# A change to a kernel

A Trainium2 kernel in raw Bass. Each change is traced through the code before it is run; then its result is given, and at the end why.

## The inputs

From the reference program:

~~~python
kernel_name = 'mk_gnn_resnorm_d2_gnn_r32_2c7373'
~~~

The reference program's inputs, by name, type and shape:

~~~text
x: float32 [3125, 256]
src: int32 [50000]
dst: int32 [50000]
edge_attr_3: float32 [50000, 3]
edge_weight: float32 [50000]
L0_gnn_Wn: float32 [3, 256, 256]
L0_gnn_bn: float32 [3, 256]
L0_gnn_Ws: float32 [3, 256, 256]
L0_gnn_bs: float32 [3, 256]
L1_gnn_W: float32 [256, 256]
L1_gnn_a_src: float32 [8, 32]
L1_gnn_a_dst: float32 [8, 32]
L1_gnn_edge_W: float32 [256, 3]
L1_gnn_edge_b: float32 [256]
L1_gnn_bias: float32 [256]
~~~

## The kernel

This version passes the check below. Parts that the changes do not touch are left out, as marked.

~~~python
from contextlib import ExitStack
import numpy as np
import concourse.bass as bass
from concourse import mybir
F32 = mybir.dt.float32
BF16 = mybir.dt.bfloat16
I32 = mybir.dt.int32
ALU = mybir.AluOpType
ACT = mybir.ActivationFunctionType
X = mybir.AxisListType.X
P = 128
SHIFT = 7
N = 3125
D = 256
E = 50000
HOPS = 3
HEADS = 8
HD = D // HEADS
EF = 3
NW = 26
HI = 32
USED = (N + P - 1) // P
EP = 125
EC = E // EP
U = 8
NC = 416
# ... lines 27 to 29 left out
HX = D + HEADS
NB = NC // 16
LAG = 2
BIG = 1.0e38
EPS = 1e-5
def build(nc, x, src, dst, edge_attr, edge_weight, Wn, bn, Ws, bs, W, a_src, a_dst, edge_W, edge_b, bias, out,
          debug=()):
    dbg = dict(debug)
    with ExitStack() as ctx:
        def sb(name, shape, dt=F32, where=ctx):
            return where.enter_context(nc.sbuf_tensor(name, shape, dt))
        def sem(name):
            return ctx.enter_context(nc.semaphore(name))
# ... lines 43 to 46 left out
        hh_dram = dram("gat_h", [NW * P, D])
# ... lines 48 to 50 left out
        identf = sb("identf", [P, P])
# ... lines 52 to 56 left out
        iota_b = sb("iota_b", [P, P], BF16)
        lane_i = sb("lane_i", [P, 1], I32)
# ... lines 59 to 70 stand in the diff
        dst_i = sb("dst_i", [P, EC], I32, sort)
        loads = sb("loads", [P, EC * (1 + EF)], F32, sort)
# ... lines 73 to 75 left out
        assert 4 * TERMS <= EC * (1 + EF)
        terms = loads[:, 0:4 * TERMS].rearrange("p (c n) -> p c n", c=4)
        rec = sb("rec", [P, EC, REC], F32, sort)
        key_f = sb("key_f", [P, EC + U], F32, sort)
        earlier = sb("earlier", [P, 2 * EP], F32, sort)
# ... lines 81 to 96 left out
        hist = sb("hist", [HI, P], F32, sort)
        table0 = sb("table0", [HI, P], F32, sort)
        table = sb("table", [HI, 2, P], F32, sort)
        small = sb("small", [HI, 8], F32, sort)
        small_i = sb("small_i", [HI, 2], I32, sort)
        started = sb("started", [HI, NC], F32, sort)
        rank = sb("rank", [P, U], F32, sort)
        pos_i = sb("pos_i", [P, 3, U], I32, sort)
# ... lines 105 to 110 stand in the diff
        lo_s = sb("lo_s", [P, NC + U])
        lo_si = sb("lo_si", [P, NC], I32)
        acc = sb("acc", [P, NW, HX])
        hcur = sb("hcur", [P, NW, D])
        x0 = sb("x0", [P, NW, HX])
        stg = sb("stg", [P, 2, 2 * D])
        stgT = sb("stgT", [P, 2, 2 * D])
        elu = sb("elu", [P, 2, 2 * D])
# ... lines 119 to 123 left out
        h_parts = [parts12[:, i * NW * HX:(i + 1) * NW * HX].rearrange("p (w d) -> p w d", w=NW) for i in range(2)]
# ... lines 125 to 130 left out
        stat = sb("stat", [P, NW, 4])
        s_sb = sb("s_sb", [P, NC, HEADS])
        dot = sb("dot", [P, NC, HEADS])
# ... lines 134 to 142 left out
        s_src = sb("s_src", [P, NW, HEADS])
        bank = [ctx.enter_context(nc.psum_tensor(f"bank{i}", [P, 512], F32)) for i in range(8)]
# ... lines 145 to 149 left out
        s_wT = sem("weight_stored")
        s_small = sem("small_weights_loaded")
# ... lines 152 to 158 left out
        s_d = sem("vector_step")
# ... lines 160 to 176 left out
        s_back = sem("records_read_back")
        s_lo = sem("los_ready")
# ... lines 179 to 184 stand in the diff
        s_x0z = sem("x_tail_cleared")
        s_clr = sem("acc_cleared")
# ... lines 187 to 189 left out
        s_add = sem("chunk_added")
# ... lines 191 to 195 left out
        s_z = sem("window_summed")
        s_stg = sem("window_staged")
        s_stT = sem("window_transposed")
        s_stTs = sem("window_transpose_stored")
        s_lin = sem("window_multiplied")
        s_ea = sem("elu_parts")
        s_em = sem("elu_exp_less_1")
        s_new = sem("window_done")
        s_hst = sem("h_stored")
        s_ln = sem("layer_norm_step")
        s_sq = sem("layer_norm_root")
# ... lines 207 to 225 left out
        s_out = sem("out_stored")
        s_dbg = sem("dbg")
        def nodes(t, cols=None):
            return t.rearrange("(w p) d -> p w d", p=P)
# ... lines 230 to 233 left out
        groups = EC // U
        def split(eng, parts, full, sem_, q):
            for i in range(3):
                nc.vector.tensor_copy(parts[i], full).then_inc(sem_, 1)
                eng.wait_ge(sem_, q + 2 * i + 1)
                if i < 2:
                    nc.vector.tensor_tensor(full, full, parts[i], ALU.subtract).then_inc(sem_, 1)
                    eng.wait_ge(sem_, q + 2 * i + 2)
# ... lines 242 to 250 stand in the diff
        sdeT = sde[:, :, :].rearrange("p (b c) h -> p b (c h)", b=NB)
# ... lines 252 to 254 left out
        def _(sp):
# ... lines 256 to 262 left out
            for k in range(HOPS):
                sp.dma_start(bias2[0:1, k, :], bn[k:k + 1, :]).then_inc(s_small, 16)
                sp.dma_start(bias2[1:2, k, :], bs[k:k + 1, :]).then_inc(s_small, 16)
# ... lines 266 to 275 stand in the diff
            sp.wait_ge(s_split, 11)
            for a in range(3):
                for b in range(3):
                    r0 = 4 * (3 * a + b)
                    sp.dma_start(ew36[r0:r0 + 4, :], ew_parts[:, b, :]).then_inc(s_small, 16)
            for m in range(2 * HOPS + 1):
# ... lines 282 to 284 left out
                sp.dma_start(wraw[:, :, :], mat.rearrange("(a p) k -> p a k", p=P)).then_inc(s_w, 16)
# ... lines 286 to 288 left out
            for k in range(2):
                sp.dma_start(recs[k][:, 0:NC, :], rows_dram[k].rearrange("(p c) k -> p c k", p=P)).then_inc(s_back, 16)
            sp.wait_ge(s_x0z, 2)
            for t in (x0, hcur):
                sp.dma_start(t[:, 0:FULLW, 0:D], x[0:FULLW * P, :].rearrange("(w p) d -> p w d", p=P)).then_inc(s_x, 16)
                sp.dma_start(t[0:N - FULLW * P, FULLW, 0:D], x[FULLW * P:N, :]).then_inc(s_x, 16)
            for k in range(HOPS - 1):
                with sp.Fori(0, NW // 2) as t:
# ... lines 297 to 305 stand in the diff
            sp.wait_ge(s_end, 16)
            sp.dma_start(eh[:, :, :, :].rearrange("h c b k -> h c (b k)"),
                         edge_dram.rearrange("(c h) k -> h c k", h=HEADS)).then_inc(s_end, 16)
            sp.wait_ge(s_al, AL_CARRY)
            sp.dma_start(carry_dram, eo[:, :, :, :].rearrange("h c b k -> h (c b k)")).then_inc(s_end, 16)
            sp.wait_ge(s_end, 48)
# ... lines 312 to 321 stand in the diff
            pool.memset(ones[:, :], 1.0).then_inc(s_lane, 1)
# ... lines 323 to 325 left out
            pool.affine_select(out=identf[:, :], in_=identf[:, :], compare_op=ALU.not_equal, fill=1.0, base=0,
# ... lines 327 to 346 left out
            def gather(p, t, table, ring, first):
                for j in range(U):
# ... lines 349 to 351 left out
                    if j % 4 == 0:
                        pool.wait_ge(s_idx, p * (2 * NC // U + 2) + 2 * t + j // 4 + 1)
                        pool.nop(nofuse=True)
                    o = gath[:, j, :] if ring is not None else gath[:, j, 0:HEADS]
                    pool.indirect_dma_start(
                        out=o, out_offset=None, in_=table,
                        in_offset=bass.IndirectOffsetOnAxis(ap=idx[:, j:j + 1], axis=0)).then_inc(s_g[j], 16)
            for k in range(HOPS):
                if k >= 1:
                    pool.wait_ge(s_hst, STORED * k)
# ... lines 362 to 371 stand in the diff
        @block.tensor
        def _(pe):
            pe.wait_ge(s_const, 4)
            for m in range(2 * HOPS + 1):
                pe.wait_ge(s_w, 16 * (m + 1))
                if m >= 2:
                    pe.wait_ge(s_wT, m - 1)
                for a in range(2):
# ... lines 380 to 385 stand in the diff
                    pe.wait_ge(s_oh, k * (groups + 1) + t + 2)
                    for j in range(0, U, 4):
                        i = pe.matmul(bank[0][:, :], ohhi[0:EP, bass.ds(t * U + j, 4), :].rearrange("p c k -> p (c k)"),
# ... lines 389 to 395 stand in the diff
                count(groups - 1, False, True).then_inc(s_hist, 1)
# ... lines 397 to 483 left out
            def transpose(k, w, s, cold):
                n = k * NW + w
                pe.wait_ge(s_stg, n + 1)
                if not cold:
                    pe.wait_ge(s_stTs, n - 1)
                for q in range(2):
                    i = pe.transpose(bank[4 + s][:, q * P:(q + 1) * P], stg[:, s, q * P:(q + 1) * P], identf[:, :])
                i.then_inc(s_stT, 1)
# ... lines 492 to 501 stand in the diff
                def pair(t, cold, last=False):
                    transpose(k, 2 * t + 1, 1, cold)
                    multiply(k, 2 * t, 0, cold)
                    if not last:
                        transpose(k, 2 * t + 2, 0, False)
                    multiply(k, 2 * t + 1, 1, cold)
                if k < HOPS:
                    pe.wait_ge(s_own, (k + 1) * NW)
                transpose(k, 0, 0, k == 0)
                pair(0, k == 0)
                with pe.Fori(1, NW // 2 - 1) as t:
                    pair(t, False)
                pair(NW // 2 - 1, False, True)
            pe.wait_ge(s_small, 16 * (2 * HOPS + 5 + 12))
# ... lines 516 to 551 left out
            def look_up(n, j, w, cold):
                pe.wait_ge(s_oneh, HOPS * NC + n + 1)
                if not cold:
                    pe.wait_ge(s_em, (HOPS - 1) * NW + n - 1)
                    pe.wait_ge(s_sde, n - 1)
                for i in range(3):
                    mm = pe.matmul(bank[6 + j % 2][:, 0:HX], onehotb[:, j % 4, :],
# ... lines 559 to 565 stand in the diff
                score(t, False)
            look_up(NC - 1, U - 1, windows(mybir.EngineType.PE, win_next, NC, 1)[0], False)
            pe.wait_ge(s_al, 4)
            for i in range(2 * NB):
# ... lines 570 to 572 left out
                pe.transpose(bank[i % 2][:, 0:P], a, identf[:, :]).then_inc(s_alT, 1)
            pe.wait_ge(s_ex, NB)
            for i in range(NB):
                if i >= 2:
                    pe.wait_ge(s_exs, i - 1)
                pe.transpose(bank[2 + i % 2][:, 0:P], alT[:, i, :], identf[:, :]).then_inc(s_exT, 1)
            def attend(t):
                for j in range(U):
# ... lines 581 to 584 left out
                    pe.wait_ge(s_add, n - 3)
                    pe.matmul(bank[4 + j % 4][:, 0:HX], onehot[:, j % 4, :], val[:, j % 4, :], start=True,
                              stop=True).then_inc(s_mm, 1)
            with pe.Fori(0, NC // U) as t:
                attend(t)
        @block.scalar
# ... lines 591 to 597 stand in the diff
                def stage(c, j):
                    nc.scalar.copy(kst[0:EP, j:j + 4], key_f[0:EP, bass.ds(c, 4)]).then_inc(s_kst, 1)
                stage(0, 0)
                stage(4, 4)
                def store_hiT(g, s):
                    act.wait_ge(s_hiT, g + 1)
                    nc.scalar.copy(ohhiT[:, 4 * s:4 * s + 4, :],
                                   bank[3 + s][0:HI, 0:4 * EP].rearrange("p (a e) -> p a e", a=4)).then_inc(s_hiTs, 1)
                def step(t, last=False):
                    for j in range(U):
                        if j % 4 == 2:
                            act.wait_ge(s_eq, 5 * (2 * (groups * k + t) + j // 4) + 4)
# ... lines 610 to 621 left out
            def hop(k, w):
                stage_idx(k, 2 * w + 1, 0)
                act.wait_ge(s_oT, k * NW + w) if not (k == 0 and isinstance(w, int)) else None
                act.nop(nofuse=True)
                h = hcur[:, bass.ds(w, 1), :].rearrange("p c d -> p (c d)")
                nc.scalar.copy(stg[:, 0, 0:D], h).then_inc(s_ostg, 1)
                stage_idx(k, 2 * w + 1, 1)
                act.wait_ge(s_oT, k * NW + w + 1)
                nc.scalar.copy(stgT[:, 0, 0:D], bank[4][:, 0:D]).then_inc(s_oTs, 1)
                stage_idx(k, 2 * w + 2, 0)
                act.wait_ge(s_oL, k * NW + w + 1)
                act.nop(nofuse=True)
                nc.scalar.copy(h, bank[6][:, 0:D]).then_inc(s_own, 1)
                stage_idx(k, 2 * w + 2, 1)
# ... lines 636 to 642 stand in the diff
                n = k * NW + w
                act.wait_ge(s_stT, n + 1)
                if not cold:
                    act.wait_ge(s_lin, n - 1)
                nc.scalar.copy(stgT[:, s, 0:D], bank[4 + s][:, 0:D]).then_inc(s_stTs, 1)
            def dense(k):
                def step(w, s, cold, more=2):
                    if more > 0:
                        store_T(k, w + 1, 1 - s, cold)
                    if more > 1:
                        stage(k, w + 2, s)
# ... lines 654 to 660 stand in the diff
                step(0, 0, k == 0)
                step(1, 1, False)
                with act.Fori(1, NW // 2 - 1) as t:
                    step(2 * t, 0, False)
                    step(2 * t + 1, 1, False)
                step(NW - 2, 0, False, 1)
                step(NW - 1, 1, False, 0)
            def stage_idx(p, t, h, first=False):
# ... lines 669 to 672 left out
                if p == HOPS and not first:
                    nc.scalar.copy(s_sb[:, bass.ds((t - 1) * U + 4 * h, 4), :],
                                   gath[:, 4 * h:4 * h + 4, 0:HEADS]).then_inc(s_ss, 1)
                r, col = (recs[0], 1) if p < HOPS else (recs[1], 0)
                nc.scalar.copy(idx[:, 4 * h:4 * h + 4],
                               r[:, bass.ds(t * U + 4 * h, 4), col].bitcast(I32)).then_inc(s_idx, 1)
            act.wait_ge(s_back, 32)
            act.wait_ge(s_lo7, 2)
            for k in range(HOPS + 1):
                if k < HOPS:
                    stage_idx(k, 0, 0, True)
                    stage_idx(k, 0, 1, True)
                    act.wait_ge(s_x, 64) if k == 0 else act.wait_ge(s_hst, STORED * k)
                    hop(k, 0)
                    with act.Fori(1, NW) as w:
# ... lines 688 to 696 stand in the diff
                for a in range(3):
                    i = nc.scalar.copy(fst[:, j:j + 4, 12 * a:12 * a + 12].rearrange("p c (b f) -> p c b f", b=3),
                                       e[:, :, 4 * a:4 * a + 4].unsqueeze(2).broadcast_to([P, 4, 3, 4]))
# ... lines 700 to 704 left out
            def keep_s_dst(n, j):
                act.wait_ge(s_hd_, n + 1)
                act.nop(nofuse=True)
                nc.scalar.copy(sde[:, bass.ds(n, 1), :].rearrange("p c h -> p (c h)"),
                               bank[6 + j % 2][:, D:HX]).then_inc(s_sde, 1)
            def store_features(g, s):
                act.wait_ge(s_eaT, g + 1)
                nc.scalar.copy(eaT[:, s, :], bank[s][0:36, 0:2 * P].bitcast(BF16)).then_inc(s_eaTs, 1)
# ... lines 713 to 742 left out
            def attend(t):
                for j in range(U):
                    n = t * U + j
                    act.wait_ge(s_mm, HOPS * NC + n - 3)
                    act.nop(nofuse=True)
                    nc.scalar.copy(val[:, j % 4, D:HX], s_sb[:, bass.ds(n, 1), :].rearrange("p c h -> p (c h)")
# ... lines 749 to 751 left out
            stage_idx(HOPS + 1, 0, 0)
            stage_idx(HOPS + 1, 0, 1)
# ... lines 754 to 760 stand in the diff
            v = nc.vector
            v.memset(zero_tile, 0.0).then_inc(s_fill, 1)
# ... lines 763 to 766 left out
            v.tensor_copy(identb[:, :], identf[:, :]).then_inc(s_const, 1)
            v.memset(key_f[0:EP, EC:EC + U], 0.0).then_inc(s_const, 1)
            v.tensor_reduce(fold[:, :], identf[:, :].rearrange("p (b i) -> p i b", i=HI), X, ALU.add).then_inc(s_const, 1)
            v.memset(earlier[0:EP, 0:EP], 1.0).then_inc(s_const, 1)
            v.tensor_copy(earlier[0:EP, EP:2 * EP], tri[0:EP, 0:EP]).then_inc(s_const, 1)
            dve.wait_ge(s_small, 16 * (2 * HOPS + 5))
# ... lines 773 to 778 stand in the diff
            v.tensor_copy(rec_i[0:EP, :, 1], dst_i[0:EP, :]).then_inc(s_rec, 1)
# ... lines 780 to 784 left out
            for k in range(2):
                key = (src_i, dst_i)[k]
                if k:
                    dve.wait_ge(s_upd, EC // 2)
                    dve.wait_ge(s_row, 2 * groups)
# ... lines 790 to 840 left out
                def ranks(pair, h, first):
                    t = 2 * pair + h
                    g = groups * k + t
                    for q in range(2):
# ... lines 845 to 848 left out
                        for j in range(4):
                            wide = (j % 2 + 1) * EP
# ... lines 851 to 869 left out
                    dve.wait_ge(s_d, 3 * g + 3)
                    if not first:
                        dve.wait_ge(s_scat[h], 16 * U * (groups // 2 * k + pair))
                    v.tensor_copy(leaving[0:EP, h, :, :], rec[0:EP, bass.ds(t * U, U), :]).then_inc(s_leave, 1)
                    v.scalar_tensor_tensor(out=place[0:EP, h, :], in0=pos_i[0:EP, 1, :], scalar=float(NC),
                                           in1=pos_i[0:EP, 2, :], op0=ALU.mult, op1=ALU.add).then_inc(s_pos, 1)
                ranks(0, 0, k == 0)
                ranks(0, 1, k == 0)
                with dve.Fori(1, groups // 2) as t:
                    ranks(t, 0, False)
                    ranks(t, 1, False)
            def los(k):
                dve.wait_ge(s_back, 32)
                ri = recs[k][:, 0:NC, :].bitcast(I32)
                q = 4 * k
                v.tensor_scalar(lo_si[:, :], ri[:, :, k], P - 1, None, ALU.bitwise_and).then_inc(s_lo, 1)
# ... lines 886 to 892 stand in the diff
                dve.wait_ge(s_lo, q + 4)
# ... lines 894 to 896 left out
            for k in range(2):
                v.memset(recs[k][:, NC:NC + U, :], 0.0).then_inc(s_lo7, 1)
            v.memset(x0[:, FULLW:NW, :], 0.0).then_inc(s_x0z, 1)
            v.memset(hcur[:, FULLW:NW, :], 0.0).then_inc(s_x0z, 1)
            los(0)
            def sum_chunks(k, t):
                row = win_late[0 if k < HOPS else 1]
# ... lines 904 to 907 left out
                for j in range(U):
                    n = k * NC + t * U + j
                    c = t * U + j
                    cold = isinstance(t, int) and k == 0
# ... lines 912 to 917 left out
                    else:
# ... lines 919 to 921 left out
                        v.tensor_tensor(val[:, j % 4, 0:D].rearrange("p (h d) -> p h d", h=HEADS),
                                        gath[:, j, :].rearrange("p (h d) -> p h d", h=HEADS),
                                        s_sb[:, bass.ds(c, 1), :].rearrange("p c h -> p (c h)").unsqueeze(2)
                                        .broadcast_to([P, HEADS, HD]), ALU.mult).then_inc(s_val, 1)
                    if not (isinstance(t, int) and j < LAG):
                        add(k, n - LAG, (j - LAG) % U, ws[j])
            def add(k, n, j, w):
                wide = D if k < HOPS else HX
                b = bank[j % 4] if k < HOPS else bank[4 + j % 4]
                dve.wait_ge(s_mm, n + 1)
                dve.wait_ge(s_add, n) if not (isinstance(n, int) and n == 0) else None
                a = acc[:, bass.ds(w, 1), 0:wide].rearrange("p c d -> p (c d)")
                v.tensor_tensor(a, a, b[:, 0:wide], ALU.add).then_inc(s_add, 1)
            def dense(k):
                def at(t, w):
                    return t[:, bass.ds(w, 1), 0:D].rearrange("p c d -> p (c d)")
# ... lines 938 to 946 stand in the diff
                def finish(w, s):
                    n = k * NW + w
                    if k == HOPS - 1:
                        dve.wait_ge(s_z, n + 1)
                        v.tensor_tensor(at(hcur, w), elu[:, s, 0:D], at(x0, w), ALU.add).then_inc(s_new, 1)
                        return
                    dve.wait_ge(s_ea, n + 1)
                    v.tensor_scalar(elu[:, s, D:2 * D], elu[:, s, D:2 * D], 1.0, -1.0, ALU.min, ALU.add).then_inc(s_em, 1)
# ... lines 955 to 965 stand in the diff
                finish(0, 0)
# ... lines 967 to 996 stand in the diff
                    dve.wait_ge(s_stg, NW * k)
# ... lines 998 to 1003 stand in the diff
                for n in range(LAG):
# ... lines 1005 to 1040 stand in the diff
                    cold = isinstance(t, int)
                    dve.wait_ge(s_lrow, n + 1)
                    if not (cold and j < 4):
# ... lines 1044 to 1046 left out
                    if not (cold and j < 2):
# ... lines 1048 to 1050 left out
            def multiply(n, j):
                dve.wait_ge(s_relu, n + 1)
                dve.wait_ge(s_sde, n + 1)
                v.tensor_tensor(prod[:, j % 4, :], encr[:, j % 4, :], bank[6 + j % 2][:, 0:D],
                                ALU.mult).then_inc(s_em, 1)
# ... lines 1056 to 1089 left out
            for b in range(NB):
                ins = v.tensor_tensor_scan(sdeT[:, b, :], brk3[:, b, 0:P], alT[:, b, :], -BIG, ALU.add, ALU.max)
# ... lines 1092 to 1097 left out
            for b in range(NB):
                ins = v.tensor_tensor_scan(dotT[:, b, ::-1], brk3[:, b, 1:P + 1][:, ::-1], sdeT[:, b, ::-1], -BIG,
# ... lines 1100 to 1104 left out
            for i in range(4):
                ins = v.tensor_copy(el[:, i, :].rearrange("h (b c) -> h c b", c=16), eh[:, :, :, i])
# ... lines 1107 to 1140 left out
            for b in range(NB):
                ins = v.tensor_tensor_scan(sdeT[:, b, :], brk3[:, b, 0:P], alT[:, b, :], cin[:, b, 0:1],
# ... lines 1143 to 1145 left out
            for b in range(NB):
                ins = v.tensor_tensor_scan(dotT[:, b, ::-1], brk3[:, b, 1:P + 1][:, ::-1], sdeT[:, b, ::-1],
# ... lines 1148 to 1155 left out
            v.tensor_copy(lo_s[:, 0:NC], lo_si[:, :]).then_inc(s_lo, 1)
            dve.wait_ge(s_lo, 21)
            v.scalar_tensor_tensor(out=lo_s[:, 0:NC], in0=lo_s[:, 0:NC], scalar=1.0, in1=recs[1][:, 0:NC, 3:4].bitcast(BF16)[:, :, 1],
                                   op0=ALU.add, op1=ALU.mult).then_inc(s_lo, 1)
            dve.wait_ge(s_lo, 22)
            v.tensor_scalar(lo_s[:, 0:NC], lo_s[:, 0:NC], -1.0, None, ALU.add).then_inc(s_lo, 1)
            dve.wait_ge(s_lo, 23)
            v.memset(acc[:, :, :], 0.0).then_inc(s_clr, 1)
# ... lines 1164 to 1166 left out
            with dve.Fori(1, NC // U) as t:
                sum_chunks(HOPS, t)
            ws = windows(mybir.EngineType.DVE, win_late[1], NC, LAG)
# ... lines 1170 to 1195 stand in the diff
    import concourse.bacc as bacc
    from concourse.bass_utils import run_bass_kernel_spmd
# ... lines 1198 to 1207 left out
~~~

## The check

Each version is built for the chip and then run in the instruction-level simulator with its race detector on. The run must end, and the outputs must be finite and agree with the reference within bounds. A version can fail by a data race, a semaphore race, a deadlock, NaN or inf, wrong values, a read of memory that it has not written, or a refusal by the build. The simulator fills memory that was never written with NaN and refuses most reads of bytes that still belong to an earlier tile. The race detector takes semaphore waits and drains, with what follows from them, as order. Queue order serves between TensorE's matmuls and transposes, except in the row-tile case below; on another engine it does not order a compute instruction's write after an earlier compute instruction's read, whatever the distance. It also counts as data races, when nothing orders them, two engines on one PSUM bank and 32-partition quadrant, reads included; two matmuls from different row tiles of one tiling mode into one bank and quadrant; and two Pool instructions in which different Q7 cores both read or both write the same 16 partitions, the cores being counted from each operand's start partition. A wait on an engine's compute instruction covers its earlier compute instructions. Most reads of SBUF or PSUM bytes last written under another tensor's name are refused, padding included.

## Change 1, to the kernel above

~~~diff
--- before.py
+++ after.py
@@ -59,12 +59,11 @@
         lane_f = sb("lane_f", [P, 1])
         win_late = [sb(f"win_{key}_late", [1, NC + U], I32) for key in ("src", "dst")]
         win_next = sb("win_dst_next", [1, NC + U], I32)
-        wT = sb("wT", [P, 2 * HOPS + 1, 2, D])
+        wT = sb("wT", [P, 2 * HOPS, 2, D])
+        w1T = sb("w1T", [P, 2, D + 2 * HEADS])
         bias6 = sb("bias6", [6, HOPS, D], BF16)
         ew36 = sb("ew36", [36, D], BF16)
         onesb = sb("onesb", [6, P], BF16)
-        asrc_b = sb("asrc_b", [P, D])
-        adst_b = sb("adst_b", [P, D])
         bias_b = sb("bias_b", [P, D])
         sort = ExitStack()
         src_i = sb("src_i", [P, EC], I32, sort)
@@ -105,6 +104,9 @@
         leaving = sb("leaving", [P, 2, U, REC], F32, sort)
         place = sb("place", [P, 2, U], I32, sort)
         wraw = sb("wraw", [P, 2, D], F32, sort)
+        a_cols = sb("a_cols", [P, 2, 2], F32, sort)
+        headmask = sb("headmask", [P, P // HD], F32, sort)
+        a_blocks = sb("a_blocks", [P, 2, 2 * HEADS], F32, sort)
         sort.close()
         recs = [sb("recs_src", [P, NC + 2 * U, REC]), sb("recs_dst", [P, NC + U, REC])]
         fst = sb("fst", [P, U, 40], BF16)
@@ -179,6 +181,20 @@
         s_x = sem("x_loaded")
         s_lo7 = sem("lo_in_records")
         s_split = sem("parts_split")
+        s_blk = sem("a_blocks_made")
+        s_wa = sem("a_columns_multiplied")
+        s_bn = sem("window_statistics")
+        s_nrm = sem("window_normalised")
+        s_p0 = sem("h_part_0_made")
+        s_kept = sem("h_kept")
+        s_p1 = sem("h_part_1_made")
+        s_r1 = sem("h_rest_of_part_0_made")
+        s_r2 = sem("h_rest_of_part_1_made")
+        s_p2 = sem("h_part_2_made")
+        s_bias = sem("bias_added")
+        s_div = sem("window_divided")
+        s_res = sem("residual_added")
+        s_fin = sem("output_window_done")
         s_kst = sem("keys_staged")
         s_fst = sem("records_staged")
         s_fsl = sem("lo_staged")
@@ -242,9 +258,10 @@
         def turn(k):
             return k if k < HOPS else k + 1
         FULLW = N // P
+        assert FULLW % 8 == 0 and FULLW * P < N
         zero_tile = ohlo[:, 0:NC * REC * 2 // P, :].bitcast(F32).rearrange("p a b -> p (a b)")
         STORED = 16 * NW // 2
-        LN_STEPS = 6
+        LN_STEPS = 3
         AL_ENDS = 6
         AL_CARRY = 17
         dotT = dot[:, :, :].rearrange("p (b c) h -> p b (c h)", b=NB)
@@ -266,10 +283,10 @@
             with nc.allow_non_contiguous_dma(reason="three short columns"):
                 sp.dma_start(ew4[0:EF, :], edge_W.rearrange("o k -> k o")).then_inc(s_small, 16)
             sp.dma_start(ew4[EF:EF + 1, :], edge_b.rearrange("(a o) -> a o", a=1)).then_inc(s_small, 16)
-            for t, v in ((asrc_b, a_src.rearrange("(a h) d -> a (h d)", a=1)),
-                         (adst_b, a_dst.rearrange("(a h) d -> a (h d)", a=1)),
-                         (bias_b, bias.rearrange("(a o) -> a o", a=1))):
-                sp.dma_start(t[:, :], v.broadcast_to([P, D])).then_inc(s_small, 16)
+            with nc.allow_non_contiguous_dma(reason="two short columns"):
+                for i, v in enumerate((a_dst, a_src)):
+                    sp.dma_start(a_cols[:, i, :], v.rearrange("(a h) d -> (h d) a", a=2)).then_inc(s_small, 16)
+            sp.dma_start(bias_b[:, :], bias.rearrange("(a o) -> a o", a=1).broadcast_to([P, D])).then_inc(s_small, 16)
             sp.wait_ge(s_split, 6)
             for a in range(3):
                 sp.dma_start(bias6[2 * a:2 * a + 2, :, :], b_parts[:, a, :, :]).then_inc(s_small, 16)
@@ -297,9 +314,11 @@
                     sp.wait_ge(s_new, NW * k + 2 * t + 2)
                     sp.dma_start(nodes(h_dram[k])[:, bass.ds(2 * t, 2), :],
                                  hcur[:, bass.ds(2 * t, 2), :]).then_inc(s_hst, 16)
-            sp.wait_ge(s_z, NW * (HOPS + 1))
-            sp.dma_start(nodes(hh_dram), x0[:, :, 0:D]).then_inc(s_hst, 16)
-            sp.wait_ge(s_ln, LN_STEPS + 2)
+            with sp.Fori(0, NW // 2) as t:
+                sp.wait_ge(s_kept, 2 * t + 2)
+                sp.dma_start(nodes(hh_dram)[:, bass.ds(2 * t, 2), :],
+                             x0[:, bass.ds(2 * t, 2), 0:D]).then_inc(s_hst, 16)
+            sp.wait_ge(s_kept, NW)
             sp.dma_start(nodes(ss_dram), s_src[:, :, :]).then_inc(s_hst, 16)
             sp.wait_ge(s_al, AL_ENDS)
             sp.dma_start(edge_dram, ends[:, :, :].rearrange("p b k -> p (b k)")).then_inc(s_end, 16)
@@ -312,10 +331,13 @@
             for c in range(16):
                 sp.dma_start(cin[c * HEADS:(c + 1) * HEADS, :, :].rearrange("p b k -> p (b k)"),
                              carry_dram[:, c * NB * 2:(c + 1) * NB * 2]).then_inc(s_end, 16)
-            sp.wait_ge(s_ln, 2 * LN_STEPS + 6)
-            sp.dma_start(out[0:FULLW * P, :].rearrange("(w p) d -> p w d", p=P), hcur[:, 0:FULLW, :]).then_inc(s_out, 16)
+            for i in range(FULLW // 8):
+                sp.wait_ge(s_fin, 8 * i + 8)
+                sp.dma_start(out[8 * i * P:(8 * i + 8) * P, :].rearrange("(w p) d -> p w d", p=P),
+                             hcur[:, 8 * i:8 * i + 8, :]).then_inc(s_out, 16)
+            sp.wait_ge(s_fin, FULLW + 1)
             sp.dma_start(out[FULLW * P:N, :], hcur[0:N - FULLW * P, FULLW, :]).then_inc(s_out, 16)
-            sp.wait_ge(s_out, 32)
+            sp.wait_ge(s_out, 16 * (FULLW // 8 + 1))
         @block.gpsimd
         def _(pool):
             pool.memset(identf[:, :], 0.0).then_inc(s_lane, 1)
@@ -362,10 +384,21 @@
                 gather(k, 0, x if k == 0 else h_dram[k - 1], k, k == 0)
                 with pool.Fori(1, NC // U) as t:
                     gather(k, t, x if k == 0 else h_dram[k - 1], k, False)
-            pool.wait_ge(s_hst, STORED * (HOPS - 1) + 32)
+            def part_2(w, s):
+                pool.wait_ge(s_r2, w + 1)
+                pool.nop(nofuse=True)
+                nc.gpsimd.tensor_copy(h_parts[2][:, bass.ds(w, 1), :].rearrange("p c d -> p (c d)"),
+                                      elu[:, s, 0:HX]).then_inc(s_p2, 1)
+            with pool.Fori(0, NW // 2) as t:
+                part_2(2 * t, 0)
+                part_2(2 * t + 1, 1)
+            pool.wait_ge(s_hst, STORED * HOPS + 16)
             pool.nop(nofuse=True)
             with pool.Fori(0, NC // U) as t:
                 gather(HOPS, t, ss_dram, None, False)
+            pool.wait_ge(s_stg, (HOPS + 1) * NW)
+            nc.gpsimd.tensor_tensor(hcur[:, :, :], hcur[:, :, :], bias_b[:, :].unsqueeze(1).broadcast_to([P, NW, D]),
+                                    ALU.add).then_inc(s_bias, 1)
             gather(HOPS + 1, 0, hh_dram, HOPS, False)
             with pool.Fori(1, NC // U) as t:
                 gather(HOPS + 1, t, hh_dram, HOPS, False)
@@ -380,6 +413,12 @@
                     for b in range(2):
                         i = pe.transpose(bank[m % 2][:, b * D + a * P:b * D + (a + 1) * P],
                                          wraw[:, a, b * P:(b + 1) * P], identf[:, :])
+                if m == 2 * HOPS:
+                    pe.wait_ge(s_blk, 6)
+                    for b in range(2):
+                        for a in range(2):
+                            i = pe.matmul(bank[2][:, 2 * HEADS * b:2 * HEADS * (b + 1)], wraw[:, a, b * P:(b + 1) * P],
+                                          a_blocks[:, a, :], start=a == 0, stop=a == 1)
                 i.then_inc(s_wT_pe, 1)
             for k in range(2):
                 def count(t, start, stop):
@@ -389,7 +428,7 @@
                                       ohlo[0:EP, bass.ds(t * U + j, 4), :].rearrange("p c k -> p (c k)"),
                                       start=start and j == 0, stop=stop and j == U - 4, skip_group_check=True)
                     return i
-                pe.wait_ge(s_wT, 2 * HOPS + 1)
+                pe.wait_ge(s_wT, 2 * HOPS + 2)
                 count(0, True, False)
                 with pe.Fori(1, groups - 1) as t:
                     count(t, False, False)
@@ -492,10 +531,13 @@
             def multiply(k, w, s, cold):
                 n = k * NW + w
                 pe.wait_ge(s_stTs, n + 1)
-                if not cold:
+                if k == HOPS and not (isinstance(w, int) and w < 2):
+                    pe.wait_ge(s_kept, w - 1)
+                elif not cold:
                     pe.wait_ge(s_z, n - 1)
+                wide, m = (D, wT[:, 2 * k]) if k < HOPS else (D + 2 * HEADS, w1T)
                 for q in range(2):
-                    i = pe.matmul(bank[6 + s][:, 0:D], stgT[:, s, q * P:(q + 1) * P], wT[:, 2 * k, q, :],
+                    i = pe.matmul(bank[6 + s][:, 0:wide], stgT[:, s, q * P:(q + 1) * P], m[:, q, :],
                                   start=q == 0, stop=q == 1)
                 i.then_inc(s_lin, 1)
             def dense(k):
@@ -559,7 +601,9 @@
                                    h_parts[i][:, bass.ds(w, 1), :].rearrange("p c k -> p (c k)"),
                                    start=i == 0, stop=i == 2)
                 mm.then_inc(s_hd_, 1)
-            pe.wait_ge(s_split, 22)
+            pe.wait_ge(s_kept, NW)
+            pe.wait_ge(s_p1, NW)
+            pe.wait_ge(s_p2, NW)
             transpose_features(0, 0)
             score(0, True)
             with pe.Fori(1, NC // U) as t:
@@ -591,7 +635,9 @@
         def _(act):
             for m in range(2 * HOPS + 1):
                 act.wait_ge(s_wT_pe, m + 1)
-                nc.scalar.copy(wT[:, m, :, :].rearrange("p a o -> p (a o)"), bank[m % 2][:, :]).then_inc(s_wT, 1)
+                o = wT[:, m, :, :] if m < 2 * HOPS else w1T[:, :, 0:D]
+                nc.scalar.copy(o, bank[m % 2][:, :].rearrange("p (a o) -> p a o", a=2)).then_inc(s_wT, 1)
+            nc.scalar.copy(w1T[:, :, D:], bank[2][:, 0:4 * HEADS].rearrange("p (a o) -> p a o", a=2)).then_inc(s_wT, 1)
             for k in range(2):
                 act.wait_ge(s_seed, k + 1)
                 nc.scalar.copy(table[:, 0, :], bank[2][0:HI, 0:P]).then_inc(s_tab, 1)
@@ -636,7 +682,9 @@
             def stage(k, w, s, cold=False):
                 if not cold:
                     act.wait_ge(s_stT, k * NW + w - 1)
-                    act.nop(nofuse=True)
+                if k == HOPS:
+                    act.wait_ge(s_nrm, w + 1)
+                act.nop(nofuse=True)
                 nc.scalar.copy(stg[:, s, 0:D], (acc if k < HOPS else hcur)[:, bass.ds(w, 1), 0:D]
                                .rearrange("p c d -> p (c d)")).then_inc(s_stg, 1)
             def store_T(k, w, s, cold=False):
@@ -654,7 +702,16 @@
                     if k < HOPS - 1:
                         act.wait_ge(s_z, k * NW + w + 1)
                         nc.scalar.activation(elu[:, s, D:2 * D], elu[:, s, 0:D], ACT.Exp).then_inc(s_ea, 1)
-                act.wait_ge(s_add, NC * (k + 1)) if k < HOPS else act.wait_ge(s_ln, LN_STEPS)
+                    if k == HOPS:
+                        keep(w, s)
+                def keep(w, s):
+                    act.wait_ge(s_lin, k * NW + w + 1)
+                    act.nop(nofuse=True)
+                    nc.scalar.copy(x0[:, bass.ds(w, 1), :].rearrange("p c d -> p (c d)"), bank[6 + s][:, 0:HX])
+                    nc.scalar.copy(s_src[:, bass.ds(w, 1), :].rearrange("p c d -> p (c d)"),
+                                   bank[6 + s][:, HX:HX + HEADS]).then_inc(s_kept, 1)
+                if k < HOPS:
+                    act.wait_ge(s_add, NC * (k + 1))
                 stage(k, 0, 0, k == 0)
                 stage(k, 1, 1, k == 0)
                 store_T(k, 0, 0, k == 0)
@@ -688,9 +745,10 @@
                         hop(k, w)
                 dense(k)
                 if k == HOPS - 1:
-                    act.wait_ge(s_ln, 4)
+                    act.wait_ge(s_ln, 2)
                     nc.scalar.activation(stat[:, :, 2], stat[:, :, 1], ACT.Sqrt).then_inc(s_sq, 1)
             act.wait_ge(s_lo7, 3)
+            act.wait_ge(s_p2, NW)
             def stage_recs(c, j):
                 e = recs[1][:, bass.ds(c, 4), 2:8].bitcast(BF16)
                 nc.scalar.copy(fst[:, j:j + 4, 36], lo_s[:, bass.ds(c, 4)]).then_inc(s_fsl, 1)
@@ -754,7 +812,7 @@
             attend(0)
             with act.Fori(1, NC // U) as t:
                 attend(t)
-            act.wait_ge(s_ln, LN_STEPS + 4 + 2 + 4)
+            act.wait_ge(s_ln, LN_STEPS + 2 + 2)
             nc.scalar.activation(stat[:, :, 2], stat[:, :, 1], ACT.Sqrt).then_inc(s_sq, 1)
         @block.vector
         def _(dve):
@@ -773,6 +831,14 @@
             split(dve, [b_parts[:, i, :, :] for i in range(3)], bias2, s_split, 0)
             v.memset(onesb[:, :], 1.0).then_inc(s_split, 1)
             split(dve, [ew_parts[:, i, :] for i in range(3)], ew4, s_split, 6)
+            v.tensor_reduce(headmask[:, :], identf[:, :].rearrange("p (b i) -> p b i", i=HD), X, ALU.add).then_inc(s_blk, 1)
+            v.memset(a_blocks[:, :, :], 0.0).then_inc(s_blk, 1)
+            dve.wait_ge(s_blk, 2)
+            for i in range(2):
+                for a in range(2):
+                    c = HEADS * i + HEADS // 2 * a
+                    v.tensor_scalar(a_blocks[:, a, c:c + HEADS // 2], headmask[:, :], a_cols[:, i, a:a + 1], None,
+                                    ALU.mult).then_inc(s_blk, 1)
             dve.wait_ge(s_in, 64)
             rec_i = rec[:, :, :].bitcast(I32)
             v.tensor_copy(rec_i[0:EP, :, 0], src_i[0:EP, :]).then_inc(s_rec, 1)
@@ -886,7 +952,8 @@
                 dve.wait_ge(s_lo, q + 1)
                 v.tensor_copy(lo_s[:, 0:NC], lo_si[:, :]).then_inc(s_lo, 1)
                 dve.wait_ge(s_lo, q + 2)
-                v.scalar_tensor_tensor(out=lo_s[:, 0:NC], in0=lo_s[:, 0:NC], scalar=1.0, in1=recs[k][:, 0:NC, 6],
+                filled = recs[0][:, 0:NC, 6] if k == 0 else recs[1][:, 0:NC, 3:4].bitcast(BF16)[:, :, 1]
+                v.scalar_tensor_tensor(out=lo_s[:, 0:NC], in0=lo_s[:, 0:NC], scalar=1.0, in1=filled,
                                        op0=ALU.add, op1=ALU.mult).then_inc(s_lo, 1)
                 dve.wait_ge(s_lo, q + 3)
                 v.tensor_scalar(lo_s[:, 0:NC], lo_s[:, 0:NC], -1.0, None, ALU.add).then_inc(s_lo, 1)
@@ -938,9 +1005,6 @@
                 def total(w, s, cold):
                     n = k * NW + w
                     dve.wait_ge(s_lin, n + 1)
-                    if k == HOPS:
-                        v.tensor_copy(at(x0, w), bank[6 + s][:, 0:D]).then_inc(s_z, 1)
-                        return
                     if not cold:
                         dve.wait_ge(s_new, n - 1)
                     v.tensor_tensor(elu[:, s, 0:D], bank[6 + s][:, 0:D], at(hcur, w), ALU.add).then_inc(s_z, 1)
@@ -955,11 +1019,10 @@
                     dve.wait_ge(s_em, n + 1)
                     v.scalar_tensor_tensor(out=at(hcur, w), in0=elu[:, s, 0:D], scalar=0.0, in1=elu[:, s, D:2 * D],
                                            op0=ALU.max, op1=ALU.add).then_inc(s_new, 1)
-                if k == HOPS:
-                    with dve.Fori(0, NW // 2) as t:
-                        total(2 * t, 0, False)
-                        total(2 * t + 1, 1, False)
-                    return
+                def stats(w):
+                    if k == HOPS - 1:
+                        dve.wait_ge(s_new, k * NW + w + 1)
+                        v.bn_stats(s_src[:, bass.ds(w, 1), 0:6].rearrange("p c d -> p (c d)"), at(hcur, w)).then_inc(s_bn, 1)
                 dve.wait_ge(s_own, (k + 1) * NW)
                 total(0, 0, k == 0)
                 total(1, 1, k == 0)
@@ -967,30 +1030,62 @@
                 with dve.Fori(1, NW // 2) as t:
                     total(2 * t, 0, False)
                     finish(2 * t - 1, 1)
+                    stats(2 * t - 2)
                     total(2 * t + 1, 1, False)
                     finish(2 * t, 0)
+                    stats(2 * t - 1)
                 finish(NW - 1, 1)
-            def layer_norm(q, r):
-                sq = acc[:, :, 0:D]
-                mean, var, root, inv = (stat[:, :, i] for i in range(4))
-                v.tensor_reduce(mean, hcur[:, :, :], X, ALU.add).then_inc(s_ln, 1)
+                stats(NW - 2)
+                stats(NW - 1)
+            def normalise(w, done):
+                h = hcur[:, bass.ds(w, 1), :].rearrange("p c d -> p (c d)")
+                v.tensor_scalar(h, h, stat[:, bass.ds(w, 1), 0], stat[:, bass.ds(w, 1), 3], ALU.subtract,
+                                ALU.mult).then_inc(done, 1)
+            def deviations(q, m, sums):
+                dve.wait_ge(s_bn, NW * (m + 1))
+                for w in range(NW):
+                    ins = v.bn_aggr(stat[:, w, 0:2], sums[:, w, 0:6])
+                ins.then_inc(s_ln, 1)
                 dve.wait_ge(s_ln, q + 1)
-                v.tensor_scalar(mean, mean, 1.0 / D, None, ALU.mult).then_inc(s_ln, 1)
-                dve.wait_ge(s_ln, q + 2)
-                mb = mean.unsqueeze(2).broadcast_to([P, NW, D])
-                v.tensor_tensor(hcur[:, :, :], hcur[:, :, :], mb, ALU.subtract).then_inc(s_d, 1)
-                dve.wait_ge(s_d, r + 1)
-                v.tensor_tensor(sq, hcur[:, :, :], hcur[:, :, :], ALU.mult).then_inc(s_d, 1)
-                dve.wait_ge(s_d, r + 2)
-                v.tensor_reduce(var, sq, X, ALU.add).then_inc(s_ln, 1)
+                v.tensor_scalar(stat[:, :, 1], stat[:, :, 1], EPS, None, ALU.add).then_inc(s_ln, 1)
+                dve.wait_ge(s_sq, m + 1)
+                v.reciprocal(stat[:, :, 3], stat[:, :, 2]).then_inc(s_ln, 1)
                 dve.wait_ge(s_ln, q + 3)
-                v.tensor_scalar(var, var, 1.0 / D, EPS, ALU.mult, ALU.add).then_inc(s_ln, 1)
-                dve.wait_ge(s_sq, 1 if q == 0 else 2)
-                v.reciprocal(inv, root).then_inc(s_ln, 1)
-                dve.wait_ge(s_ln, q + 5)
-                v.tensor_tensor(hcur[:, :, :], hcur[:, :, :], inv.unsqueeze(2).broadcast_to([P, NW, D]),
-                                ALU.mult).then_inc(s_ln, 1)
-                dve.wait_ge(s_ln, q + 6)
+            def split_h():
+                def part_1(w, s, cold):
+                    rest = elu[:, s, 0:HX]
+                    row = x0[:, bass.ds(w, 1), :].rearrange("p c d -> p (c d)")
+                    p0 = h_parts[0][:, bass.ds(w, 1), :].rearrange("p c d -> p (c d)")
+                    dve.wait_ge(s_kept, w + 1)
+                    v.tensor_copy(p0, row).then_inc(s_p0, 1)
+                    dve.wait_ge(s_p0, w + 1)
+                    if not cold:
+                        dve.wait_ge(s_p2, w - 1)
+                    v.tensor_tensor(rest, row, p0, ALU.subtract).then_inc(s_r1, 1)
+                    dve.wait_ge(s_r1, w + 1)
+                    p1 = h_parts[1][:, bass.ds(w, 1), :].rearrange("p c d -> p (c d)")
+                    v.tensor_copy(p1, rest).then_inc(s_p1, 1)
+                    dve.wait_ge(s_p1, w + 1)
+                    v.tensor_tensor(rest, rest, p1, ALU.subtract).then_inc(s_r2, 1)
+                normalise(0, s_nrm)
+                normalise(1, s_nrm)
+                normalise(2, s_nrm)
+                part_1(0, 0, True)
+                normalise(3, s_nrm)
+                part_1(1, 1, True)
+                with dve.Fori(1, NW // 2 - 1) as t:
+                    normalise(2 * t + 2, s_nrm)
+                    part_1(2 * t, 0, False)
+                    normalise(2 * t + 3, s_nrm)
+                    part_1(2 * t + 1, 1, False)
+                part_1(NW - 2, 0, False)
+                part_1(NW - 1, 1, False)
+            def split_features():
+                full = dot[:, 0:NC // 2, :].rearrange("p c (a f) -> p (c a) f", f=4)
+                v.tensor_copy(full, recs[1][:, 0:NC, 3:7]).then_inc(s_split, 1)
+                dve.wait_ge(s_split, 12)
+                rb = recs[1][:, 0:NC, 2:8].bitcast(BF16)
+                split(dve, [rb[:, :, 4 * i:4 * i + 4] for i in range(3)], full, s_split, 12)
             dve.wait_ge(s_x, 64)
             for k in range(HOPS):
                 if k:
@@ -998,6 +1093,8 @@
                 v.memset(acc[:, :, :], 0.0).then_inc(s_clr, 1)
                 dve.wait_ge(s_clr, k + 1)
                 sum_chunks(k, 0)
+                if k == 1:
+                    split_features()
                 with dve.Fori(1, NC // U) as t:
                     sum_chunks(k, t)
                 ws = windows(mybir.EngineType.DVE, win_late[0], NC, LAG)
@@ -1005,36 +1102,11 @@
                     add(k, k * NC + NC - LAG + n, U - LAG + n, ws[n])
                 dve.wait_ge(s_add, NC * (k + 1))
                 dense(k)
-            dve.wait_ge(s_new, HOPS * NW)
-            R = 3 * 2 * groups
-            layer_norm(0, R)
-            R += 2
-            dense(HOPS)
-            dve.wait_ge(s_z, (HOPS + 1) * NW)
-            h4 = x0[:, :, 0:D]
-            pr = acc[:, :, 0:D]
-            for i, (a, o) in enumerate(((asrc_b, s_src[:, :, :]), (adst_b, x0[:, :, D:HX]))):
-                for w in range(2):
-                    half = slice(w * NW // 2, (w + 1) * NW // 2)
-                    v.tensor_tensor(pr[:, half, :], h4[:, half, :],
-                                    a[:, :].unsqueeze(1).broadcast_to([P, NW // 2, D]), ALU.mult).then_inc(s_d, 1)
-                    R += 1
-                    dve.wait_ge(s_d, R)
-                    for ww in range(w * NW // 2, (w + 1) * NW // 2):
-                        ins = v.tensor_reduce(o[:, ww, :], pr[:, ww, :].rearrange("p (h d) -> p h d", h=HEADS),
-                                              X, ALU.add)
-                    ins.then_inc(s_ln, 1)
-                    dve.wait_ge(s_ln, LN_STEPS + 2 * i + w + 1)
             los(1)
-            full = dot[:, 0:NC // 2, :].rearrange("p c (a f) -> p (c a) f", f=4)
-            v.tensor_copy(full, recs[1][:, 0:NC, 3:7]).then_inc(s_split, 1)
-            dve.wait_ge(s_split, 12)
-            rb = recs[1][:, 0:NC, 2:8].bitcast(BF16)
-            split(dve, [rb[:, :, 4 * i:4 * i + 4] for i in range(3)], full, s_split, 12)
+            deviations(0, 0, s_src)
+            split_h()
             v.tensor_copy(lo_s[:, NC:NC + U], lo_s[:, NC - U:NC]).then_inc(s_lo7, 1)
             dve.wait_ge(s_lo7, 3)
-            dve.wait_ge(s_hst, STORED * (HOPS - 1) + 32)
-            split(dve, [h_parts[i][:, :, :] for i in range(3)], x0[:, :, :], s_split, 17)
             def score(t):
                 for j in range(U):
                     n = t * U + j
@@ -1170,26 +1242,37 @@
             for n in range(LAG):
                 add(HOPS, HOPS * NC + NC - LAG + n, U - LAG + n, ws[n])
             dve.wait_ge(s_add, NC * (HOPS + 1))
-            q = LN_STEPS + 4
+            q = LN_STEPS
             v.tensor_scalar(x0[:, :, D:HX], acc[:, :, D:HX], 1e-10, None, ALU.max).then_inc(s_ln, 1)
             dve.wait_ge(s_ln, q + 1)
             v.reciprocal(s_src[:, :, :], x0[:, :, D:HX]).then_inc(s_ln, 1)
             dve.wait_ge(s_ln, q + 2)
-            for w in range(NW):
-                ins = v.tensor_tensor(acc[:, w, 0:D].rearrange("p (h d) -> p h d", h=HEADS),
-                                      acc[:, w, 0:D].rearrange("p (h d) -> p h d", h=HEADS),
-                                      s_src[:, w, :].unsqueeze(2).broadcast_to([P, HEADS, HD]), ALU.mult)
-            ins.then_inc(s_d, 1)
-            R += 1
-            dve.wait_ge(s_d, R)
-            v.tensor_tensor(acc[:, :, 0:D], acc[:, :, 0:D], bias_b[:, :].unsqueeze(1).broadcast_to([P, NW, D]),
-                            ALU.add).then_inc(s_d, 1)
-            R += 1
-            dve.wait_ge(s_d, R)
-            v.tensor_tensor(hcur[:, :, :], hcur[:, :, :], acc[:, :, 0:D], ALU.add).then_inc(s_d, 1)
-            R += 1
-            dve.wait_ge(s_d, R)
-            layer_norm(q + 2, R)
+            dve.wait_ge(s_bias, 1)
+            def divide(w):
+                a = acc[:, bass.ds(w, 1), 0:D].rearrange("p c (h d) -> p (c h) d", h=HEADS)
+                v.tensor_tensor(a, a, s_src[:, bass.ds(w, 1), :].rearrange("p c h -> p (c h)").unsqueeze(2)
+                                .broadcast_to([P, HEADS, HD]), ALU.mult).then_inc(s_div, 1)
+            def residual(w):
+                h = hcur[:, bass.ds(w, 1), :].rearrange("p c d -> p (c d)")
+                dve.wait_ge(s_div, w + 1)
+                v.tensor_tensor(h, h, acc[:, bass.ds(w, 1), 0:D].rearrange("p c d -> p (c d)"), ALU.add).then_inc(s_res, 1)
+            def stats(w):
+                dve.wait_ge(s_res, w + 1)
+                v.bn_stats(x0[:, bass.ds(w, 1), 0:6].rearrange("p c d -> p (c d)"),
+                           hcur[:, bass.ds(w, 1), :].rearrange("p c d -> p (c d)")).then_inc(s_bn, 1)
+            divide(0)
+            divide(1)
+            residual(0)
+            with dve.Fori(2, NW) as w:
+                divide(w)
+                residual(w - 1)
+                stats(w - 2)
+            residual(NW - 1)
+            stats(NW - 2)
+            stats(NW - 1)
+            deviations(q + 2, 1, x0)
+            for w in range(FULLW + 1):
+                normalise(w, s_fin)
 _INS = ['x', 'src', 'dst', 'edge_attr_3', 'edge_weight', 'L0_gnn_Wn', 'L0_gnn_bn', 'L0_gnn_Ws', 'L0_gnn_bs',
         'L1_gnn_W', 'L1_gnn_a_src', 'L1_gnn_a_dst', 'L1_gnn_edge_W', 'L1_gnn_edge_b', 'L1_gnn_bias']
 def kernel(**inputs):
~~~

### Trace

1. The hunks, in order.
   - Allocations: `wT` shrinks to 6 matrices. `w1T` [P,2,272] is new. `asrc_b` and `adst_b` go. `a_cols`, `headmask` and `a_blocks` join the sort stack.
   - Fourteen semaphores are added. `LN_STEPS` goes from 6 to 3.
   - SP: `a_cols` loads, h stored per window pair on `s_kept`, output stored in groups of 8 on `s_fin`.
   - Pool: `part_2` copies, and a bias add into `hcur`.
   - PE: matmuls into bank 2 for w1T, `wT` wait 2*HOPS+2, wider `multiply`, waits before scoring.
   - ACT: w1T copies, `keep`, a `s_nrm` wait, Sqrt waits.
   - DVE: `a_blocks`, the `filled` operand, `stats`, `deviations`, `split_h`, `split_features` in hop 1, a per-window tail.

2. Small loads. Does the count still match `s_small >= 16*(2*HOPS+5)`? There are 6 bias rows, the `ew4` pair, two `a_cols` and one `bias_b`: 11 = 2*3+5. `a_cols[:, i, :]` is [128,2], and the source "(a h) d -> (h d) a" with a=2 gives h=4, d=32, so 128 by 2. Element (p,a) is the flat value a*128+p, which matches row a*128+p of W. "(h d)" has strides 32 and 1, so it merges.

3. `a_blocks`. `headmask` sums identf over i of 32 columns, so it is [P,4], one where p//32==b. Column c = 8i+4a gets headmask*a_cols[:,i,a], so dst heads fill 0..7 and src heads fill 8..15. The memset and reduce are awaited at `s_blk` 2, and four writes reach 6. `a_cols` is covered by the earlier `s_small` wait.

4. w1T matmul. out[m,n] = sum over p of wraw[p,a,b*128+m]*a_blocks[p,a,n]. With W as [out,in], that is sum over o of W[o,in]*a[o], the score column for input b*128+m. Regions are b*16..b*16+16, each group closed before the next opens, and accumulation runs a=0 then a=1 consecutively. The start of b=1 clears only bits, so finished data stays. The identity `i.then_inc(s_wT_pe)` lands on the last matmul; the wait at `m >= 2` does not concern bank 2.

5. Bank 2's next writer is the seed on PE, after `count`, which waits `s_wT >= 2*HOPS+2` = 8. ACT makes 7 increments in the loop and the eighth for `w1T[:, :, D:]`, so bank 2 has been read. `D:` is 16 wide per a, and bank 2 columns 0:32 reshape to (2,16). The earlier copy `w1T[:, :, 0:D]` takes 512 columns in (2,256). Both fit. Other uses of `wraw` and wT index 2k+1 up to 5 fit in 6 matrices; index 6 is used only through `w1T`.

6. Sort-stack reuse. `sort.close()` frees `a_cols`, `headmask`, `a_blocks`, after which later tensors overlay the bytes. Would a later tile overwrite `a_blocks` before PE reads it? PE's matmul precedes s_wT 8, which precedes counts, ranks and the scatters, and the readback follows the scatters. DVE's later writes come after the sort. Sort size grows by 16+16+128 bytes; `wT` loses 2048 and `w1T` adds 2176, while the two broadcasts lose 2048. Space falls.

7. `filled`. Before, in0 read column 6 of recs[1] as fp32. `split_features` now overwrites columns 2:8 with bf16 parts in hop 1, and `los(1)` runs afterwards. Column 6 of fp32 `3:7` is feature index 3, the edge flag (1 for filled, 0 for none). Its first bf16 part is rb index 0*4+3, counted from column 2. Index 3 lies in fp32 column 3, upper half. `recs[1][:, 0:NC, 3:4].bitcast(BF16)[:, :, 1]` is exactly that. The unchanged tail reads the same expression already. Column 1 and 0, the indices, are untouched by 2:8.

8. `split_features` in hop 1 writes `dot`. `dot` is also in use in the hops? Its printed use is the scratch `full` and `dotT` later; `parts12` and `eh` views of left-out lines cannot be judged. It waits `s_split >= 12` after the copy: 6+1+5=12 is the total reached by the first two splits and the memset (split makes 3+2=5; 5+1+5=11), and the copy makes 12. split with q=12 reaches 17. SP's `s_split` 11 is unchanged. The `s_sb` copies of pass 3 are unaffected.

9. `bn_stats` in the last hop. `stats(w)` writes s_src[:, w, 0:6] from hcur window w, after `s_new` k*NW+w+1. For t, `finish(2t-1)` then `stats(2t-2)`, then `finish(2t)`, `stats(2t-1)`; the remaining NW-2 and NW-1 come after. Count is 26, and `deviations(0,0,..)` waits 26. bn_stats of 256 elements yields 6 values (count, mean, count*var for even and odd), which bn_aggr merges into mean and variance. The Trainium skill does not say the format in detail; the 6-wide output and 2-wide result fit it. The variance is the population one, consistent with 1/D.

10. `s_src` is later overwritten by ACT `keep`, in window w. Is that ordered after bn_aggr's reads? `keep` waits `s_lin` k*NW+w+1, from PE, after stage waiting `s_nrm >= w+1`, which DVE issues after `deviations` waited `s_ln` q+1 and q+3. Ordered.

11. `s_ln`: bn_aggr 1, EPS add 2, ACT waits 2, Sqrt, `s_sq` 1, reciprocal 3. LN_STEPS=3. Tail: max 4, reciprocal 5, then q+2=5: aggr 6, EPS add 7, and ACT waits 3+2+2=7. EPS add waits `s_ln` q+1, so the aggr is visible. `s_sq >= 2`. Reciprocal 8. Balanced.

12. `normalise` in place on hcur, `s_nrm`. Scalars `stat[:, ds(w,1), 0]` are [P,1]. ACT's `stage` at k==HOPS: stage(HOPS,0) waits `s_nrm` 1 and s_stT k*NW+w-1 unless cold. Is `stg` slot reuse fine? As in other passes. DVE's lookahead is three before part_1(0). ACT step(0) does store_T(1), stage(2) needing `s_nrm` 3, then keep(0). DVE: normalise 0,1,2, then part_1(0) waits `s_kept` 1. Stage(2) satisfied; keep(0) then. Step(1): store_T(2), stage(3) needing normalise(3), issued after part_1(0). No cycle. General w: step(w) stages w+2 before keep(w), and normalise(w+2) precedes part_1(w). At the end, step NW-2 has more=1. t's last is NW//2-2=11: normalise 24 and 25. All 26 occur.

13. PE `multiply` at k==HOPS: `s_kept >= w-1` for w>=2, so keep(w-2) frees bank 6+s. For static w<2, elif not cold waits `s_z` n-1, k*NW+w-1 = 77 or 78, and s_z totals HOPS*NW=78. Met, and the total of the last hop's windows read banks 6 and 7. In pair t, transpose(2t+1) waits `s_stg`, and `stgT` reuse by store_T waits `s_lin` n-1. Chain: keep(w) waits lin w, multiply(w) waits stTs w and kept w-2. PE: transpose(2t+1) before multiply(2t) needs stage(w+1), done in step w-1. No cycle. For w register, `isinstance(w,int)` false and wait w-1; last pair static w=24,25 gives 23,24.

14. `keep` copies 264 columns to x0, then 8 to s_src with the increment on the second. A wait covers earlier ones. x0 in the last hop is read by DVE `finish`; ACT's keep comes after `s_nrm`, hence after `s_bn` on all new windows. Banks 6/7: DVE last total read precedes. x0 column order: dst scores at 256..263, src at 264..271; old code put adst in x0[D:HX], asrc in s_src. Match.

15. `part_1`: p0 from x0, `rest` in elu slot s. elu columns 0:264 of 512. Reuse waits `s_p2 >= w-1`, so Pool's copy of w-2 is done. Part_2 waits `s_r2` w+1. DVE r2 of w-2 against r1 of w: Pool waited r2, so covered. Cold elu writes: previous readers were DVE's `finish` and ACT's Exp (only k<HOPS-1). DVE's finish of hop 2 is closed by `s_bn`. h_parts[0] and [1] lie in `parts12`, or whichever line; h_parts[2] is in a left-out line. If they alias `acc`, ACT's `stage` reads acc in hop 2, closed before `s_nrm`.

16. h stores: SP Fori waits `s_kept` 2t+2 and sends 13 DMAs, 208=STORED. `s_hst` at hops: 2*208, then 208 more = STORED*3, plus 16 for ss. Pool waits STORED*HOPS+16, the total of all, so no ambiguity. The tail's bn_stats into x0[0:6] follows gathers that waited this.

17. Pool bias add: waits `s_stg >= 4*26`, so ACT's reads of hcur finished. DVE's normalise finished before. DVE reads hcur again after `s_bias` 1. SP's hop stores read hcur only in hops 0 and 1. Pool input broadcast along windows, all in SBUF, legal. GpSimd's full-tensor op needs no other order; ACT waits `s_p2` too.

18. Sequence of Pool against ACT: Pool's part_2 precedes gathering, and ACT's `s_idx` staging for pass HOPS lies after dense. ACT then waits `s_p2` NW, and PE scoring waits kept, p1, p2. p0 is covered by DVE's later p1. Pool gather(HOPS) waits `s_idx` set by ACT later; no reverse need.

19. Tail: divide(w) reads s_src after q+2, in place on acc; residual waits `s_div` w+1; stats waits `s_res`. Writing x0[:, w, 0:6] does not touch D:HX, read by the reciprocal. acc's adds are covered by `s_add`. deviations waits s_bn 52. `normalise(w, s_fin)` for 25 windows, FULLW=24, 24%8=0. SP waits 8,16,24,25; rows 3072..3125 last; out total 16*4=64. The bias add in hcur is before the second norm, as required.

20. Removed `s_d` and `R`: no printed later wait needs them. The scan's left-out lines use `s_al`. Removed `s_hst` wait before the x0 split: x0 is no longer overwritten there. `s_ss` and others unchanged.

21. The riskiest new access is ACT's `keep` overwriting `s_src` and `x0` while DVE statistics lived there; `s_nrm` behind `dve.wait_ge(s_ln, q + 3)` closes it. The remaining doubt lies in left-out aliases of `dot`, `h_parts` and `elu`. The forecast is a pass.

Verdict before the run: it passes the check (chance of passing: 70 in 100).

### Result

The version passed the check.

## Why change 1 passed

A near version failed with a data race:

~~~text
PsumBankConflict: PSUM bank conflict (core 0): DVE READ(bank6) and the earlier Activation READ(bank6) both use PSUM bank 6, partitions 0-31, and nothing orders them: the earlier instruction is Activation instruction #1583 and engine DVE is only synchronized with Activation instructions through #1581.
Prior Instruction I-4288 : ACT TensorCopy out=[dt.float32@s_src_set:[[208, 128], [1, 8]]] in=[dt.float32@bank6_set+264:[[512, 128], [1, 8]]]  update:S[h_kept]++1
[cut]
~~~

From that version to this one (the hunks that bear on the fault; one other is left out):

~~~diff
--- before.py
+++ after.py
@@ -531,8 +532,8 @@
                 n = k * NW + w
                 pe.wait_ge(s_stTs, n + 1)
-                if not cold:
-                    pe.wait_ge(s_z, n - 1)
                 if k == HOPS and not (isinstance(w, int) and w < 2):
                     pe.wait_ge(s_kept, w - 1)
+                elif not cold:
+                    pe.wait_ge(s_z, n - 1)
                 wide, m = (D, wT[:, 2 * k]) if k < HOPS else (D + 2 * HEADS, w1T)
                 for q in range(2):
@@ -707,7 +708,5 @@
                     act.wait_ge(s_lin, k * NW + w + 1)
                     act.nop(nofuse=True)
-                    nc.scalar.copy(h_parts[0][:, bass.ds(w, 1), :].rearrange("p c d -> p (c d)"),
-                                   bank[6 + s][:, 0:HX]).then_inc(s_p0, 1)
-                    nc.scalar.copy(x0[:, bass.ds(w, 1), 0:D].rearrange("p c d -> p (c d)"), bank[6 + s][:, 0:D])
+                    nc.scalar.copy(x0[:, bass.ds(w, 1), :].rearrange("p c d -> p (c d)"), bank[6 + s][:, 0:HX])
                     nc.scalar.copy(s_src[:, bass.ds(w, 1), :].rearrange("p c d -> p (c d)"),
                                    bank[6 + s][:, HX:HX + HEADS]).then_inc(s_kept, 1)
@@ -1056,11 +1055,13 @@
                 def part_1(w, s, cold):
                     rest = elu[:, s, 0:HX]
+                    row = x0[:, bass.ds(w, 1), :].rearrange("p c d -> p (c d)")
+                    p0 = h_parts[0][:, bass.ds(w, 1), :].rearrange("p c d -> p (c d)")
+                    dve.wait_ge(s_kept, w + 1)
+                    v.tensor_copy(p0, row).then_inc(s_p0, 1)
                     dve.wait_ge(s_p0, w + 1)
                     if not cold:
                         dve.wait_ge(s_p2, w - 1)
-                    v.tensor_tensor(rest, bank[6 + s][:, 0:HX],
-                                    h_parts[0][:, bass.ds(w, 1), :].rearrange("p c d -> p (c d)"),
-                                    ALU.subtract).then_inc(s_z, 1)
-                    dve.wait_ge(s_z, HOPS * NW + w + 1)
+                    v.tensor_tensor(rest, row, p0, ALU.subtract).then_inc(s_r1, 1)
+                    dve.wait_ge(s_r1, w + 1)
                     p1 = h_parts[1][:, bass.ds(w, 1), :].rearrange("p c d -> p (c d)")
                     v.tensor_copy(p1, rest).then_inc(s_p1, 1)
~~~

The delicate place is the use of banks 6 and 7 in the dense pass `k == HOPS`. Each bank is written by `multiply` on PE and must not then be read by two engines with nothing to order them. In this version ACT alone drains it: `keep` copies `bank[6 + s][:, 0:HX]` to `x0` and `bank[6 + s][:, HX:HX + HEADS]` to `s_src`, with `s_kept` on the second copy. DVE's `part_1` waits `s_kept >= w + 1` and takes its input from `row`, a slice of `x0`, so DVE never touches the bank there. PE refills the bank only after `pe.wait_ge(s_kept, w - 1)`.

In the near version DVE read `bank[6 + s][:, 0:HX]` itself, and its only wait on that window's ACT copies was on `s_p0`, which ACT raised on the first of its three. ACT's later copy into `s_src` still read the bank. The message names that copy, I-4288 with `h_kept`, as Activation #1583, while DVE was synchronized only through #1581. The rule comes from the check and the message, and the Trainium skill's PSUM page agrees: two engines on one bank and quadrant collide, reads included. That DVE read was most likely the `v.tensor_tensor(rest, ...` subtraction, as the printed message does not show the DVE instruction.

On a chip. No chip run of this version is shown, and a pass in the simulator leaves that open.

The trace in hindsight. The forecast was right. Steps 12 to 15 decided it, in substance: `s_kept` gates PE's refill and DVE's `part_1`, which reads `x0`. Step 14 did not say that ACT is the only reader of the bank, the point on which the near version fails; step 21 named the `s_src` overwrite as riskiest instead.

False: step 7, "in0 read column 6 of recs[1]": in the old line `in0` is `lo_s[:, 0:NC]`, and column 6 is read by `in1=recs[k][:, 0:NC, 6]`. Step 8, "6+1+5=12 is the total reached by the first two splits and the memset": that total is 5+1+5=11, as the parenthesis beside it says, and the copy makes 12. Step 14, "x0 column order" with src at 264..271: `x0` has only `HX` = 264 columns; 264..271 are columns of the bank, and `keep` copies them to `s_src`. Step 21, that DVE statistics lived in `x0` as well when `keep` overwrote it: those of the first norm are in `s_src` alone, and the ones in `x0` are written later, in the tail.

Steps 8, 15 and 20 rested on left-out lines about `dot`, `parts12` and `s_d`; the pass settles those doubts for the simulator.

To carry over. When a change lets a second engine take part in draining a PSUM bank and quadrant, check that something orders its reads with all of the other engine's reads there, such as a wait that covers the other engine's last read, not only its first, or that it reads an SBUF copy instead.
